# Masked graph attention block with feed-forward, then a graph-attention layer

A Trainium2 kernel in raw Bass, and a series of changes to it. Each change is traced through the code, then its result is given.

The kernel runs an attention block with a feed-forward part over the N rows of a graph, then a second graph-attention layer over the same edges, in NC chunks of 512 rows. Five engine programs stand under one `Block`; each finishes in a `tail`, and `ends` picks at run time whether a second pass comes first. In the tail TensorE writes fixed PSUM banks (`B_FF`, `B_OUT`, `B_TURN`, `B_HID`, `BANK_A`, `BANK_B`), ScalarE and VectorE drain them, GpSimd adds biases and folds edge counts, and SP moves masks, counts and sums between DRAM and SBUF. For each output chunk `degrees` sums the counts, `weights` forms the softmax weights, `add_parts` joins the neighbour sums, `project_sums` projects them, and `residual` and `finish` normalise and emit rows. Banks and shared tiles are handed over only by counting semaphores, such as `den_step` (four per chunk), `y_step` (six), `s_made` and `y_done` (two each).

## The inputs

The reference program's inputs, by name, type and shape:

~~~text
x: float32 [4096, 128]
adj: int32 [4096, 4096]
L0_gnn_w_qkv: float32 [128, 384]
L0_gnn_w_proj: float32 [128, 128]
L0_gnn_b_proj: float32 [128]
L0_gnn_w1: float32 [128, 512]
L0_gnn_b1: float32 [512]
L0_gnn_w2: float32 [512, 128]
L0_gnn_b2: float32 [128]
L0_gnn_g1: float32 [128]
L0_gnn_be1: float32 [128]
L0_gnn_g2: float32 [128]
L0_gnn_be2: float32 [128]
L1_gnn_Wt: float32 [64, 128]
L1_gnn_bt: float32 [64]
L1_gnn_Wa: float32 [1, 64]
L1_gnn_ba: float32 [1]
L1_gnn_Wp: float32 [128, 64]
L1_gnn_bp: float32 [128]
L1_gnn_gamma: float32 [128]
L1_gnn_beta: float32 [128]
~~~

## The kernel

This version passes the check below. Parts that the changes do not touch are left out, as marked.

~~~python
from contextlib import ExitStack
import concourse.bass as bass
from concourse import mybir
F32 = mybir.dt.float32
BF16 = mybir.dt.bfloat16
I32 = mybir.dt.int32
ALU = mybir.AluOpType
ACT = mybir.ActivationFunctionType
AX = mybir.AxisListType
ds = bass.ds
P = 128
D = 128
H, HD = 8, 16
HG = H // 2
CH = 512
SUB = CH // P
VW = HD + 1
RT = 32
FF = 512
HID = 64
UNIT = 2.0 ** 40
BIG = 2.0 ** 60
NEG = -9000000000000000.0
SAFE = 66.0
EPS = 1e-5
SLOTS = 6
LEAD = 4
MRING = 8
MGROUP = 4
MAHEAD = 4
PREP = 2 * CH // P
def gnn_kernel(nc, x, adj, adj_t, wq_rows, wk_rows, wv, w_proj, b_proj, w1, b1, w2, b2, g1, be1, g2, be2,
               Wt, wt_t, bt, Wa, ba, wp2, bp, gamma, beta, out):
    N = x.shape[0]
    NT, NC = N // P, N // CH
    TLS = 2 * NC * NT
    TILES = NC * NT
    GROUPS = TILES // MGROUP
    SCALE = float(HD) ** -0.5
    m_dram = nc.dram_tensor("mask_t", (NC, P, NT, CH), BF16).ap()
    a_dram = nc.dram_tensor("attn_t", (NC, P, 2, CH), F32).ap()
    inv_dram = nc.dram_tensor("inverse_t", (NC, H, CH), F32).ap()
    d_dram = nc.dram_tensor("counts_t", (NC, P, MGROUP, CH), BF16).ap()
    shift_dram = nc.dram_tensor("shift_t", (3 * H, N), BF16).ap()
    with ExitStack() as ctx:
        def sb(name, shape, dt):
            return ctx.enter_context(nc.sbuf_tensor(name, shape, dt))
        def sem(name):
            return ctx.enter_context(nc.semaphore(name))
# ... lines 50 to 70 left out
        ps = ctx.enter_context(nc.psum_tensor("ps", [P, 8, CH], F32))
# ... lines 72 to 167 left out
        hid, rest_h = wb(SUB, HID + 1), wb(SUB, HID)
        s_row, e1, e0, mx = wb(NT), wb(NT), wb(NT), wb(NT)
        b_sb, s_sb = wb(CH), wb(CH)
        x2c, y, y_out = wb(SUB, D), wb(SUB, D), [wb(SUB, D), wb(SUB, D)]
        csT, csum_w = wb(P), wb(D)
        ybn, ymv, yrs = wb(SUB, 6), wb(SUB, 2), wb(SUB)
        den, aw, ew = wb(SUB), wb(SUB), wb(SUB)
        counts_sb = [wb(MGROUP * CH // 2).bitcast(BF16).rearrange("p (t q) -> p t q", q=CH) for _ in range(2)]
        BANK_A, BANK_B = (0, 3), (1, 4)
        NM = FF // P
        HALF = NT // 2
        ERING = 5
        B_FF, B_OUT, B_ACC, B_TURN, B_HID, B_PROJ = 0, 2, 3, 5, 6, 7
        counted, counts_stored = sem("counted"), sem("counts_stored")
        counts_in = [sem("counts_in0"), sem("counts_in1")]
        tail_in = sem("tail_in")
        acc_in = [sem("acc_in0"), sem("acc_in1")]
# ... lines 185 to 187 left out
        xb_made = sem("xb_made")
        x1_made, bn2_made, mv2_made = sem("x1_made"), sem("bn2_made"), sem("mv2_made")
        eps2_added, rstd2_made, x1b_made = sem("eps2_added"), sem("rstd2_made"), sem("x1b_made")
        warmed = sem("warmed")
        h2_made, h2_turned, h2T_made = sem("h2_made"), sem("h2_turned"), sem("h2T_made")
        ff1_done, gelu_made, ff2_done = sem("ff1_done"), sem("gelu_made"), sem("ff2_done")
        x2_made, x2b_made, x2_turned, x2T_made = sem("x2_made"), sem("x2b_made"), sem("x2_turned"), sem("x2T_made")
        hid_done, hid_made, hsum_made = sem("hid_done"), sem("hid_made"), sem("hsum_made")
        h_hi_made, h_rest_made, h_mid_made, h_lo_made = (sem("h_hi_made"), sem("h_rest_made"), sem("h_mid_made"),
                                                         sem("h_lo_made"))
        hsum_zeroed = sem("hsum_zeroed")
        edges_in = [sem(f"edges_in{u}") for u in range(ERING)]
        edges_used = sem("edges_used")
        row_step, e_made = sem("row_step"), sem("e_made")
        cs_done, cs_copied, csw_done, csw_made = sem("cs_done"), sem("cs_copied"), sem("csw_done"), sem("csw_made")
        b_copied, s_made = sem("b_copied"), sem("s_made")
        folded, low_summed, deg_done = sem("folded"), sem("low_summed"), sem("deg_done")
        y_done = sem("y_done")
        den_step, x2c_made, y_step, scaled = sem("den_step"), sem("x2c_made"), sem("y_step"), sem("scaled")
        yr_added, yr_made = sem("yr_added"), sem("yr_made")
        out_made, out_stored = sem("out_made"), [sem("out_stored0"), sem("out_stored1")]
        turns = [0, 2, 1] + list(range(3, 2 * NC))
        def per_row(v, n=D):
            return v.rearrange("p (a d) -> p a d", a=1).to_broadcast([P, SUB, n])
        def by_tile(b, n=D):
            return ps[:, b, 0:SUB * n].rearrange("p (s d) -> p s d", s=SUB)
        def y_bank(s):
            b, at = (B_OUT, s * D) if s < 2 else (B_HID, P + (s - 2) * D)
            return ps[:, b, at:at + D]
        def proj_bank(c):
            return B_PROJ if c > 0 else B_FF + 1
        LOADED = 16 * 4
        def load_sums(sp, c):
            if c >= 2:
                sp.wait_ge(attT_made, c - 1)
                sp.wait_ge(xb_made, c - 1)
            for g in range(2):
                rows_of = a_dram[c, :, g, :].rearrange("(h r) n -> h r n", r=RT)
                sp.dma_start(outs[c % 2][g * HG * HD:(g + 1) * HG * HD, 0, :], rows_of[:, 0:HD, :])\
                    .then_inc(acc_in[c % 2], 16)
            sp.dma_start(outs[c % 2][:, 1, :], inv_dram[c].rearrange("h (a n) -> h a n", a=1).to_broadcast([H, HD, CH]))\
                .then_inc(acc_in[c % 2], 16)
            sp.dma_start(xr[c % 2][:, :, :], x[c * CH:(c + 1) * CH, :].rearrange("(s p) d -> p s d", p=P))\
                .then_inc(acc_in[c % 2], 16)
# ... lines 232 to 240 left out
        def store_inverse(sp, c):
            sp.wait_ge(inverted, c + 1)
            sp.dma_start(inv_dram[c % NC].rearrange("h (s n) -> (h s) n", s=HD), head_sums[:, :])\
                .then_inc(inverse_stored, 16)
        def invert(dve, c):
            dve.wait_ge(sums_in, 16 * H * (c + 1))
            nc.vector.reciprocal(head_sums[:, :], head_sums[:, :]).then_inc(inverted, 1)
        def load_edges(sp, i):
            if i >= ERING:
                sp.wait_ge(edges_used, i - ERING + 1)
            j, half = turns[i] // 2, turns[i] % 2
            sp.dma_start(edges[:, i % ERING, :, :], m_dram[j, :, half * HALF:(half + 1) * HALF, :])\
                .then_inc(edges_in[i % ERING], 16)
        def load_counts(sp, j):
            if j >= 2:
                sp.wait_ge(deg_done, j - 1)
            sp.dma_start(counts_sb[j % 2], d_dram[j, :, :, :]).then_inc(counts_in[j % 2], 16)
        def tail_parameters(sp):
            for dst, src in ((w1_sb, w1), (w2_sb[:, :, :], w2.rearrange("(m p) d -> p m d", p=P)),
                             (wp_sb, w_proj), (wp2_sb, wp2), (wt_aug[:, 0:HID], wt_t), (wt_raw[0:HID, :], Wt),
                             (wa_c[0:HID, :], Wa.rearrange("a b -> b a"))):
                sp.dma_start(dst, src).then_inc(tail_in, 16)
            for r, v in ((bproj_r, b_proj), (b2_r, b2), (bp_r, bp), (gamma_r, gamma), (beta_r, beta),
                         (bt_r[:, 0:HID], bt), (wa_r, Wa.rearrange("a b -> (a b)")), (ba_r, ba)):
                sp.dma_start(r, v.rearrange("(a n) -> a n", a=1).to_broadcast([P, v.shape[0]])).then_inc(tail_in, 16)
            for m in range(NM):
                sp.dma_start(b1_c[:, m:m + 1], b1[m * P:(m + 1) * P].rearrange("(p a) -> p a", a=1))\
                    .then_inc(tail_in, 16)
            for dst, src in ((g2_c, g2), (be2_c, be2)):
                sp.dma_start(dst, src.rearrange("(p a) -> p a", a=1)).then_inc(tail_in, 16)
        N_TAIL_IN = 16 * (17 + NM)
        def tail_sync(sp, R, store_counts):
            for u in range(2):
                sp.wait_ge(mask_stored[u], 16 * (GROUPS // 2) * R)
                sp.wait_ge(adj_loaded[u], 16 * (GROUPS // 2) * R)
            store_counts(NC * R - 1)
            sp.wait_ge(inverse_stored, 16 * (NC * R - 1))
            load_sums(sp, 0)
            load_sums(sp, 1)
            for g in range(2):
                sp.wait_ge(acc_copied[g], NC * R)
                sp.dma_start(a_dram[NC - 1, :, g, :], acc_sb[:, g, :]).then_inc(acc_stored, 16)
            load_sums(sp, 2)
            load_head_sums(sp, NC * R - 1)
            sp.wait_ge(scored, TLS * R)
            load_edges(sp, 0)
            load_sums(sp, 3)
            load_edges(sp, 1)
            load_sums(sp, 4)
            store_inverse(sp, NC * R - 1)
            load_sums(sp, 5)
            load_edges(sp, 2)
# ... lines 293 to 299 left out
            load_counts(sp, 1)
            for n in range(ERING, 2 * NC):
                load_edges(sp, n)
                if n % 2 == 1 and n // 2 < NC:
# ... lines 304 to 306 left out
        def tail_gpsimd(pool, R):
            pool.wait_ge(tail_in, N_TAIL_IN)
            pool.wait_ge(scored, TLS * R)
            def input_bias(c):
                pool.wait_ge(acc_in[c % 2], LOADED * (c // 2 + 1))
                if c >= 2:
                    pool.wait_ge(x1_made, c - 1)
                nc.gpsimd.tensor_tensor(xb[c % 2], xr[c % 2], per_row(bproj_r), ALU.add).then_inc(xb_made, 1)
            def root(c):
                pool.wait_ge(eps2_added, c + 1)
                nc.gpsimd.tensor_tensor(rstd2, rstd2, cols[:, 8:9].to_broadcast([P, SUB]), ALU.pow)\
                    .then_inc(rstd2_made, 1)
            def x1_bias(c):
                pool.wait_ge(x1_made, c + 1)
                if c == 0:
                    pool.wait_ge(h2_made, 1)
                elif c >= 2:
                    pool.wait_ge(x2_made, c - 1)
                nc.gpsimd.tensor_tensor(x1b[c % 2], x1[c % 2], per_row(b2_r), ALU.add).then_inc(x1b_made, 1)
            def x2_bias(c):
                pool.wait_ge(x2_made, c + 1)
                nc.gpsimd.tensor_tensor(x2_sb[:, c * SUB:(c + 1) * SUB, :], x2, per_row(bp_r), ALU.add)\
                    .then_inc(x2b_made, 1)
            def hidden_sum(c):
                pool.wait_ge(hid_made, c + 1)
                if c == 0:
                    pool.wait_ge(hsum_zeroed, 1)
                else:
                    pool.wait_ge(hsum_made, c)
                nc.gpsimd.tensor_tensor(hsum, hsum, hid[:, :, 0:HID], ALU.add).then_inc(hsum_made, 1)
            input_bias(0)
            nc.gpsimd.memset(onesf, 1.0)
            nc.gpsimd.memset(hsum, 0.0).then_inc(hsum_zeroed, 1)
            input_bias(1)
            root(0)
            x1_bias(0)
            for i in range(NC):
                if i + 1 < NC:
                    root(i + 1)
                    x1_bias(i + 1)
                if i + 2 < NC:
                    input_bias(i + 2)
                x2_bias(i)
                if i >= 1:
                    hidden_sum(i - 1)
            hidden_sum(NC - 1)
            def fold_counts(j):
                c = counts_sb[j % 2]
                pool.wait_ge(counts_in[j % 2], 16 * (j // 2 + 1))
                nc.gpsimd.tensor_tensor(c[:, 0:2, :], c[:, 0:2, :], c[:, 2:4, :], ALU.add).then_inc(folded, 1)
                pool.wait_ge(folded, 2 * j + 1)
                nc.gpsimd.tensor_tensor(c[:, 0, :], c[:, 0, :], c[:, 1, :], ALU.add).then_inc(folded, 1)
            fold_counts(0)
            fold_counts(1)
            for n in range(NC + 1):
                at = slice(0, SUB) if n < NC - 1 else slice(2 * (n - NC + 1), 2 * (n - NC + 1) + 2)
                pool.wait_ge(yr_added, n + 1)
                nc.gpsimd.tensor_tensor(yrs[:, at], yrs[:, at], cols[:, 8:9].to_broadcast([P, at.stop - at.start]),
                                        ALU.pow).then_inc(yr_made, 1)
                if n + 2 < NC:
                    fold_counts(n + 2)
        def tail_scalar(act, R):
            act.wait_ge(tail_in, N_TAIL_IN)
            nc.scalar.activation(small[:, 7, 0:1], cols[:, 9:10], ACT.Gelu_apprx_tanh).then_inc(warmed, 1)
            def turned_h2(c):
                act.wait_ge(h2_turned, c + 1)
                if c >= 1:
                    act.wait_ge(ff1_done, NM * c)
                nc.scalar.activation(h2T, ps[:, B_TURN, :], ACT.Identity, bias=be2_c, scale=g2_c)\
                    .then_inc(h2T_made, 1)
            def gelu(c, m):
                act.wait_ge(ff1_done, NM * c + m + 1)
                if c >= 1:
                    act.wait_ge(ff2_done, c)
                nc.scalar.activation(ff[:, m, :], ps[:, B_FF + m % 2, :], ACT.Gelu_apprx_tanh,
                                     bias=b1_c[:, m:m + 1]).then_inc(gelu_made, 1)
            def turned_x2(c):
                act.wait_ge(x2_turned, c + 1)
                if c >= 1:
                    act.wait_ge(hid_done, c)
                nc.scalar.activation(x2T, ps[:, B_HID, :], ACT.Copy).then_inc(x2T_made, 1)
            def hidden_high(c):
                act.wait_ge(hid_made, c + 1)
                nc.scalar.activation(h3[:, c * SUB:(c + 1) * SUB, 0:HID], hid[:, :, 0:HID], ACT.Copy)\
                    .then_inc(h_hi_made, 1)
            def hidden_middle(c):
                act.wait_ge(h_rest_made, c + 1)
                nc.scalar.activation(h3[:, c * SUB:(c + 1) * SUB, HID:2 * HID], rest_h, ACT.Copy)\
                    .then_inc(h_mid_made, 1)
            act.wait_ge(wa_made, 1)
            nc.scalar.activation(wt_aug[:, HID:HID + 1], ps[:, B_HID, 0:1], ACT.Copy).then_inc(wa_copied, 1)
            turned_h2(0)
            for i in range(NC):
# ... lines 400 to 418 left out
            def low_sums(j):
                act.wait_ge(low_summed, j + 1)
                if j > 0:
                    act.wait_ge(s_made, 2 * j)
                nc.scalar.activation(b_sb, ps[:, BANK_B[j % 2], :], ACT.Copy).then_inc(b_copied, 1)
            def store(j):
                for u in range(2):
                    at = j * CH + u * CH // 2
                    act.wait_ge(out_made, 2 * j + u + 1)
                    act.dma_start(out[at:at + CH // 2, :].rearrange("(s p) d -> p s d", p=P),
                                  y_out[j % 2][:, 2 * u:2 * u + 2, :]).then_inc(out_stored[j % 2], 16)
            for j in range(NC):
                low_sums(j)
                if j == 0:
                    act.wait_ge(cs_done, 1)
                    nc.scalar.activation(csT[0:HID, :], ps[0:HID, B_OUT, 0:P], ACT.Copy).then_inc(cs_copied, 1)
                    act.wait_ge(csw_done, 1)
                    nc.scalar.activation(csum_w, ps[:, B_OUT, P:2 * P], ACT.Copy).then_inc(csw_made, 1)
# ... lines 437 to 439 left out
        def tail_vector(dve, R, copy_acc):
# ... lines 441 to 443 left out
            dve.wait_ge(bt_step, 1)
            nc.vector.tensor_reduce(bt_r[:, HID:HID + 1], small[:, 0:4, :], AX.XY, ALU.add).then_inc(bt_step, 1)
            dve.wait_ge(bt_step, 2)
            nc.vector.tensor_tensor(bt_r[:, HID:HID + 1], bt_r[:, HID:HID + 1], ba_r, ALU.add).then_inc(bt_step, 1)
            def normalise_att(c):
                dve.wait_ge(acc_in[c % 2], LOADED * (c // 2 + 1))
                if c >= 2:
                    dve.wait_ge(projected, c - 1)
                nc.vector.tensor_tensor(attT[c % 2], outs[c % 2][:, 0, :], outs[c % 2][:, 1, :], ALU.mult)\
                    .then_inc(attT_made, 1)
            def first_sum(c):
                dve.wait_ge(projected, c + 1)
                dve.wait_ge(xb_made, c + 1)
                if c >= 2:
                    dve.wait_ge(x1b_made, c - 1)
                    dve.wait_ge(h2_made, c - 1)
                nc.vector.tensor_tensor(x1[c % 2], by_tile(proj_bank(c)), xb[c % 2], ALU.add).then_inc(x1_made, 1)
                dve.wait_ge(x1_made, c + 1)
                for s in range(SUB):
# ... lines 463 to 469 left out
                if c >= 1:
                    dve.wait_ge(h2_made, c)
                nc.vector.tensor_scalar(rstd2, mv2[:, :, 1], EPS, None, ALU.add).then_inc(eps2_added, 1)
            def normalise_x1(c):
                dve.wait_ge(rstd2_made, c + 1)
# ... lines 475 to 480 left out
            def second_sum(c):
                dve.wait_ge(ff2_done, c + 1)
                dve.wait_ge(x1b_made, c + 1)
                if c >= 1:
                    dve.wait_ge(x2_turned, c)
                    dve.wait_ge(x2b_made, c)
                nc.vector.tensor_tensor(x2, by_tile(B_OUT), x1b[c % 2], ALU.add).then_inc(x2_made, 1)
            def hidden(c):
                dve.wait_ge(hid_done, c + 1)
# ... lines 490 to 503 left out
            def hidden_low(c):
                at = slice(c * SUB, (c + 1) * SUB)
                dve.wait_ge(h_mid_made, c + 1)
                nc.vector.tensor_tensor(h3[:, at, 2 * HID:3 * HID], rest_h, h3[:, at, HID:2 * HID],
                                        ALU.subtract).then_inc(h_lo_made, 1)
# ... lines 509 to 529 left out
            hidden_low(NC - 2)
            hidden(NC - 1)
            hidden_parts(NC - 1)
            hidden_low(NC - 1)
            dve.wait_ge(h_lo_made, NC)
            nc.vector.tensor_scalar(mx, s_row, NEG, None, ALU.max).then_inc(row_step, 1)
            dve.wait_ge(row_step, 1)
            nc.vector.tensor_tensor(e1, s_row, mx, ALU.subtract)
            nc.vector.tensor_scalar(e0, mx, -1.0, NEG, ALU.mult, ALU.add).then_inc(row_step, 1)
            dve.wait_ge(e_made, 1)
            nc.vector.tensor_tensor(e1, e1, e0, ALU.subtract).then_inc(row_step, 1)
            dve.wait_ge(row_step, 3)
            def add_parts(j):
                for u in range(2):
                    at = slice(u * CH // 2, (u + 1) * CH // 2)
                    dve.wait_ge(b_copied, j + 1)
                    dve.wait_ge(edges_used, turns.index(2 * j + 1) + 1)
                    if j > 0:
                        dve.wait_ge(y_done, 2 * j - 1 + u)
                    nc.vector.tensor_tensor(s_sb[:, at], ps[:, BANK_A[j % 2], at], b_sb[:, at], ALU.add)\
                        .then_inc(s_made, 1)
            def weights(j):
                at = slice(j * SUB, (j + 1) * SUB)
                dve.wait_ge(deg_done, j + 1)
                if j > 0:
                    dve.wait_ge(y_step, 6 * j)
                nc.vector.tensor_tensor(den, ps[:, B_HID, 0:SUB], e1[:, at], ALU.mult).then_inc(den_step, 1)
                dve.wait_ge(den_step, 4 * j + 1)
                nc.vector.scalar_tensor_tensor(out=den, in0=e0[:, at], scalar=float(N), in1=den,
                                               op0=ALU.mult, op1=ALU.add).then_inc(den_step, 1)
                dve.wait_ge(den_step, 4 * j + 2)
                nc.vector.reciprocal(den, den).then_inc(den_step, 1)
                dve.wait_ge(den_step, 4 * j + 3)
                nc.vector.tensor_tensor(ew, e0[:, at], den, ALU.mult)
                nc.vector.tensor_tensor(aw, e1[:, at], den, ALU.mult).then_inc(den_step, 1)
                dve.wait_ge(den_step, 4 * j + 4)
                if j == 0:
                    dve.wait_ge(csw_made, 1)
                for s in range(SUB):
                    last = nc.vector.scalar_tensor_tensor(out=x2c[:, s, :], in0=csum_w, scalar=ew[:, s:s + 1],
                                                          in1=x2_sb[:, j * SUB + s, :], op0=ALU.mult, op1=ALU.add)
                last.then_inc(x2c_made, 1)
            def residual(j, u):
                dve.wait_ge(x2c_made, j + 1)
                dve.wait_ge(y_done, 2 * j + u + 1)
                if j > 0:
                    dve.wait_ge(out_made, 2 * j - 1 + u)
                for s in range(2 * u, 2 * u + 2):
                    last = nc.vector.scalar_tensor_tensor(out=y[:, s, :], in0=y_bank(s),
                                                          scalar=aw[:, s:s + 1], in1=x2c[:, s, :],
                                                          op0=ALU.mult, op1=ALU.add)
                last.then_inc(y_step, 1)
                dve.wait_ge(y_step, 6 * j + 3 * u + 1)
                for s in range(2 * u, 2 * u + 2):
                    last = nc.vector.bn_stats(ybn[:, s, :], y[:, s, :])
                last.then_inc(y_step, 1)
                dve.wait_ge(y_step, 6 * j + 3 * u + 2)
                for s in range(2 * u, 2 * u + 2):
                    last = nc.vector.bn_aggr(ymv[:, s, :], ybn[:, s, :])
                last.then_inc(y_step, 1)
            def add_eps(j, at):
                dve.wait_ge(y_step, 6 * j + 3 * (at.stop // 2))
                if j > 0:
                    dve.wait_ge(out_made, 2 * j)
                nc.vector.tensor_scalar(yrs[:, at], ymv[:, at, 1], EPS, None, ALU.add).then_inc(yr_added, 1)
            def finish(j, at, n):
                for s in range(at.start, at.stop):
                    last = nc.vector.scalar_tensor_tensor(out=y[:, s, :], in0=y[:, s, :], scalar=ymv[:, s, 0:1],
                                                          in1=gamma_r, op0=ALU.subtract, op1=ALU.mult)
                last.then_inc(scaled, 1)
                dve.wait_ge(scaled, n + 1)
                dve.wait_ge(yr_made, n + 1)
                if j > 1:
                    dve.wait_ge(out_stored[j % 2], 32 * (j // 2))
                for s in range(at.start, at.stop):
                    last = nc.vector.scalar_tensor_tensor(out=y_out[j % 2][:, s, :], in0=y[:, s, :], scalar=yrs[:, s:s + 1],
                                                          in1=beta_r, op0=ALU.mult, op1=ALU.add)
                    if s % 2 == 1:
                        last.then_inc(out_made, 1)
            for j in range(NC):
                weights(j)
                add_parts(j)
                if j + 1 < NC:
                    residual(j, 0)
                    residual(j, 1)
                    add_eps(j, slice(0, SUB))
                    finish(j, slice(0, SUB), j)
                else:
                    for u in range(2):
                        residual(j, u)
                        add_eps(j, slice(2 * u, 2 * u + 2))
                    for u in range(2):
                        finish(j, slice(2 * u, 2 * u + 2), j + u)
        def tail_tensor(pe, R, products):
            pe.wait_ge(tail_in, N_TAIL_IN)
            def project(c):
                pe.wait_ge(attT_made, c + 1)
                if c >= 1:
                    pe.wait_ge(x1_made, c)
                else:
                    pe.wait_ge(opened, TLS * R)
                    pe.wait_ge(premasked, 2 * TLS * R)
                if c == 1:
                    pe.wait_ge(acc_copied[1], NC * R)
                for s in range(SUB):
                    last = nc.tensor.matmul(ps[:, proj_bank(c), s * D:(s + 1) * D], attT[c % 2][:, s * P:(s + 1) * P],
                                            wp_sb, start=True, stop=True)
                last.then_inc(projected, 1)
            def turn_h2(c):
                pe.wait_ge(h2_made, c + 1)
                if c >= 1:
                    pe.wait_ge(h2T_made, c)
                for s in range(SUB):
                    last = nc.tensor.transpose(ps[:, B_TURN, s * P:(s + 1) * P], h2[:, s, :], identf[:, :])
                last.then_inc(h2_turned, 1)
            def turn_x2(c):
                pe.wait_ge(x2_made, c + 1)
                if c >= 1:
                    pe.wait_ge(hid_made, c)
                else:
                    pe.wait_ge(wa_copied, 1)
                for s in range(SUB):
                    last = nc.tensor.transpose(ps[:, B_HID, s * P:(s + 1) * P], x2[:, s, :], identf[:, :])
                last.then_inc(x2_turned, 1)
            def ff1(c, ms):
# ... lines 655 to 670 left out
            def hidden(c):
                pe.wait_ge(x2T_made, c + 1)
                for s in range(SUB):
                    last = nc.tensor.matmul(ps[:, B_HID, s * (HID + 1):(s + 1) * (HID + 1)],
                                            x2T[:, s * P:(s + 1) * P], wt_aug[:, 0:HID + 1], start=True, stop=True)
                last.then_inc(hid_done, 1)
# ... lines 677 to 685 left out
            for i in range(NC):
# ... lines 687 to 694 left out
                if i >= 1:
                    hidden(i - 1)
            def sums_low(i):
                n = turns[i]
                j, half = n // 2, n % 2
                pe.wait_ge(edges_in[i % ERING], 16 * (i // ERING + 1))
                if half == 0 and j >= 2:
                    pe.wait_ge(b_copied, j - 1)
                for t in range(half * HALF, (half + 1) * HALF):
                    r = (t % 2) * HID
                    last = nc.tensor.matmul(ps[r:r + HID, BANK_B[j % 2], :], h3[:, t, 2 * HID:3 * HID],
                                            edges[:, i % ERING, t % HALF, :], start=t < 2, stop=t >= NT - 2)
                if half == 1:
                    last.then_inc(low_summed, 1)
            def sums_high(i):
                n = turns[i]
                j, half = n // 2, n % 2
                if half == 0 and j >= 2:
                    pe.wait_ge(s_made, 2 * j - 2)
                for t in range(half * HALF, (half + 1) * HALF):
                    last = nc.tensor.matmul(ps[:, BANK_A[j % 2], :], h3[:, t, 0:2 * HID],
                                            edges[:, i % ERING, t % HALF, :], start=t == 0, stop=t == NT - 1)
                last.then_inc(edges_used, 1)
            def column_sums():
                pe.wait_ge(hsum_made, NC)
                pe.wait_ge(x2_made, NC)
                for s in range(SUB):
                    last = nc.tensor.matmul(ps[0:HID, B_OUT, 0:P], hsum[:, s, :], onesf,
                                            start=s == 0, stop=s == SUB - 1)
                last.then_inc(cs_done, 1)
            def project_columns():
                pe.wait_ge(cs_copied, 1)
                nc.tensor.matmul(ps[:, B_OUT, P:2 * P], csT[0:HID, :], wp2_sb[0:HID, :], start=True, stop=True)\
                    .then_inc(csw_done, 1)
            def degrees(j):
                pe.wait_ge(folded, 2 * j + 2)
                if j > 0:
                    pe.wait_ge(y_step, 6 * j - 2)
                for s in range(SUB):
                    last = nc.tensor.matmul(ps[:, B_HID, s:s + 1], counts_sb[j % 2][:, 0, s * P:(s + 1) * P],
                                            one_col[:, 0:1], start=True, stop=True)
                last.then_inc(deg_done, 1)
            def project_sums(j):
                for u in range(2):
                    pe.wait_ge(s_made, 2 * j + u + 1)
                    if u == 1:
                        pe.wait_ge(den_step, 4 * j + 1)
                    elif j == 0:
                        pe.wait_ge(csw_made, 1)
                    else:
                        pe.wait_ge(y_step, 6 * j - 5)
                    for s in range(2 * u, 2 * u + 2):
                        last = nc.tensor.matmul(y_bank(s), s_sb[:, s * P:(s + 1) * P], wp2_sb,
                                                start=True, stop=True)
                    last.then_inc(y_done, 1)
            pe.wait_ge(h_lo_made, NC // 2)
            pe.wait_ge(gelu_made, NM * NC)
            pe.wait_ge(x1_made, NC)
            sums_low(0)
            turn_x2(NC - 1)
            sums_high(0)
            hidden(NC - 1)
            sums_low(1)
            sums_high(1)
            pe.wait_ge(h_lo_made, NC)
            sums_low(2)
            column_sums()
            degrees(0)
            sums_high(2)
            project_columns()
            sums_low(3)
            project_sums(0)
            degrees(1)
            sums_high(3)
            for j in range(2, NC):
                sums_low(2 * j)
                project_sums(j - 1)
                sums_high(2 * j)
                sums_low(2 * j + 1)
                degrees(j)
                sums_high(2 * j + 1)
            project_sums(NC - 1)
        block = ctx.enter_context(nc.Block())
        gm_used = [0]
        def gm_part(n):
            gm_used[0] += n
            return pool_words[:, gm_used[0] - n:gm_used[0]]
        gm_adj = gm_part(N).bitcast(I32)
        gm_mask = gm_part(N // 2).bitcast(BF16)
        gm_s = gm_part(N)
        gm_q = gm_part(6 * P // 2).bitcast(BF16).rearrange("p (g i q) -> p g i q", g=2, i=3)
        gm_c = gm_part(2 * H).rearrange("p (a h) -> p a h", h=H)
        gm_c3 = gm_part(2 * H).bitcast(BF16)[:, 0:3 * H].rearrange("p (a h) -> p a h", h=H)
        gm_ct = gm_part(P // 2).bitcast(BF16)
# ... lines 789 to 814 left out
        def maximum_none(eng):
            eng.sem_inc(settled, 1)
        def maximum_vector(dve):
            nc.vector.memset(q_shift[:, :, :], 0.0).then_inc(gm_zeroed, 1)
            dve.sem_inc(gm_maxed, 1)
            with dve.Fori(0, NT) as T:
# ... lines 821 to 826 left out
                for h in range(H):
                    dve.wait_ge(gm_scored, T * H + h + 1)
                    dve.wait_ge(gm_maxed, T * H + h + 1)
                    nc.vector.tensor_tensor(gm_s, ps[:, 0:NC, :].rearrange("p b n -> p (b n)"), gm_mask,
                                            ALU.add).then_inc(gm_masked, 1)
                    dve.wait_ge(gm_masked, T * H + h + 1)
                    nc.vector.tensor_reduce(gm_c[:, 0, h:h + 1], gm_s, AX.X, ALU.max, negate=True)\
# ... lines 834 to 864 left out
        def settle(eng):
            eng.sem_inc(settled, 1)
        def rows(hh):
            return slice(RT * hh, RT * hh + RT)
        BOUND_STEP = 2 * NT + 8 * 4 * NC + 16
# ... lines 870 to 881 left out
        def bank(k, hh):
            return (first_bank[k] + hh) % 6
        def pair_bank(k, u):
            return (first_bank[k] + HG + u) % 6
        def ends(eng, tail, second):
            eng.wait_ge(flag_made, 4)
            small_scores = eng.value_load(flag[0:1, 0:1], min_val=0, max_val=1)
            with eng.If(small_scores > 0):
                tail(eng, 1)
            with eng.Else():
                second(eng)
                tail(eng, 2)
        def all_reach(eng, signal):
            eng.drain().then_inc(signal, 1)
            eng.wait_ge(signal, 5)
            settle(eng)
        @block.sync
        def _(sp):
            def load_x(j):
                if j >= 3:
                    sp.wait_ge(xn_made, j - 2)
                sp.dma_start(x_sb[:, j % 3, :, :],
                             x[j * CH:(j + 1) * CH, :].rearrange("(s p) d -> p s d", p=P)).then_inc(x_in[j], 16)
            def load_adj(G):
                if G >= 2:
                    sp.wait_ge(mask_made, MGROUP * (G - 1))
                c, t = G * MGROUP // NT % NC, G * MGROUP % NT
                sp.dma_start(adj_in[:, G % 2, :, :], adj_t[c, :, t:t + MGROUP, :]).then_inc(adj_loaded[G % 2], 16)
            def store_mask(G):
                sp.wait_ge(mask_made, MGROUP * (G + 1))
                c, t, at = G * MGROUP // NT % NC, G * MGROUP % NT, (G % 2) * MGROUP
                sp.dma_start(m_dram[c, :, t:t + MGROUP, :], m01[:, at:at + MGROUP, :])\
                    .then_inc(mask_stored[G % 2], 16)
            def store_counts(c):
                sp.wait_ge(counted, 16 * (NT // MGROUP) * (c + 1))
                sp.dma_start(d_dram[c % NC, :, :, :], counts[:, :, :]).then_inc(counts_stored, 16)
            def store_acc(c):
                for g in range(2):
                    sp.wait_ge(acc_copied[g], c + 1)
                    sp.dma_start(a_dram[c % NC, :, g, :], acc_sb[:, g, :]).then_inc(acc_stored, 16)
# ... lines 922 to 975 left out
            def tail(sp, R):
                tail_sync(sp, R, store_counts)
            ends(sp, tail, second)
        @block.gpsimd
        def _(pool):
# ... lines 981 to 1011 left out
            def query_low(j, g):
                at = slice(j * CH, j * CH + CH)
                pool.wait_ge(q_mid_made, 2 * j + g + 1)
                nc.gpsimd.tensor_tensor(q_pack[:, g, 2, at], rest_q[:, g, :], q_pack[:, g, 1, at], ALU.subtract)\
                    .then_inc(q_lo_made[g], 1)
            def square(j, i):
# ... lines 1018 to 1023 left out
                if j == 0:
                    nc.gpsimd.tensor_tensor(sq_sum[:, i, :], hi, hi, ALU.mult).then_inc(sq_made, 1)
                else:
                    pool.wait_ge(summed, 4 * (j - 1) + i)
                    nc.gpsimd.tensor_tensor(sq, hi, hi, ALU.mult).then_inc(sq_made, 1)
            def add_square(j, i):
                pool.wait_ge(sq_made, 4 * j + i + 1)
                nc.gpsimd.tensor_tensor(sq_sum[:, i, :], sq_sum[:, i, :], sq, ALU.add).then_inc(summed, 1)
            norm_steps = [(square, 0, i) for i in range(4)]
            norm_steps += [(f, j, i) for j in range(1, NC) for i in range(4) for f in (square, add_square)]
# ... lines 1034 to 1046 left out
            def make_mask(X):
                G = X // MGROUP
# ... lines 1049 to 1056 left out
            def post_mask(k):
                pr = probs[:, k % SLOTS, 0, 0:CH]
                pool.wait_ge(opened, k + 1)
                pool.wait_ge(mask_made, k // 2 + 1)
                nc.gpsimd.tensor_tensor(pr, pr, m01[:, (k // 2) % MRING, :], ALU.mult).then_inc(postmasked, 1)
            root(0)
            root(1)
# ... lines 1064 to 1126 left out
            def query_high(j):
                at = slice(j * CH, j * CH + CH)
                for g in range(2):
                    b = 4 + g if j == 0 else pair_bank(PREP * (j - 1) + 5, g)
                    act.wait_ge(q_done, 2 * j + g + 1)
                    nc.scalar.activation(q_pack[:, g, 0, at], ps[:, b, :], ACT.Copy).then_inc(q_hi_made, 1)
            def key_middle(j):
                at = slice(j * CH, j * CH + CH)
                for g in range(2):
                    act.wait_ge(k_rest_made, 2 * j + g + 1)
                    nc.scalar.activation(k_pack[:, g, 0, at], rest_k[:, g, :], ACT.Copy).then_inc(k_mid_made, 1)
            def query_middle(j):
                at = slice(j * CH, j * CH + CH)
                for g in range(2):
                    act.wait_ge(q_rest_made, 2 * j + g + 1)
                    nc.scalar.activation(q_pack[:, g, 1, at], rest_q[:, g, :], ACT.Copy).then_inc(q_mid_made, 1)
            def values(j):
                act.wait_ge(v_done, j + 1)
                nc.scalar.activation(
                    v_sb[:, j * SUB:(j + 1) * SUB, :].rearrange("p s (h k) -> p s h k", k=VW)[:, :, :, 0:HD],
                    ps[:, pair_bank(PREP * j, 1), :].rearrange("p (s h k) -> p s h k", s=SUB, h=H), ACT.Copy)\
                    .then_inc(v_made, 1)
            def exp_direct(k):
                act.wait_ge(scored, k + 1)
                if k >= SLOTS:
                    act.wait_ge(pv_done, k - SLOTS + 1)
                nc.scalar.activation(probs[:, k % SLOTS, 0, 0:CH], ps[:, bank(k, 0), :], ACT.Exp, scale=UNIT)\
                    .then_inc(opened, 1)
            def exp_rest(k):
                pr = probs[:, k % SLOTS, :, :].rearrange("p a n -> p (a n)")[:, CH:HG * CH]
                act.wait_ge(premasked, 2 * k + 2)
                nc.scalar.activation(pr, pr, ACT.Exp, scale=UNIT).then_inc(exped, 1)
# ... lines 1159 to 1194 left out
        def _(dve):
# ... lines 1196 to 1240 left out
            def key_low(j, g):
                at = slice(j * CH, j * CH + CH)
                dve.wait_ge(k_mid_made, 2 * j + g + 1)
                nc.vector.scalar_tensor_tensor(out=k_pack[:, g, 1, at], in0=k_pack[:, g, 0, at],
                                               scalar=cols[:, 3:4], in1=rest_k[:, g, :],
                                               op0=ALU.mult, op1=ALU.add).then_inc(k_lo_made, 1)
            def pre_mask(k, hh, n):
                b = bank(k, hh)
# ... lines 1249 to 1272 left out
            def largest_norms(k):
                dve.wait_ge(norms_done, 1)
                nc.vector.tensor_reduce(small[:, 2, 0:1], ps[:, pair_bank(k, 0), :], AX.X, ALU.max)\
                    .then_inc(bound_step, 1)
# ... lines 1277 to 1297 left out
            dve.wait_ge(params_in, 80)
            nc.vector.tensor_scalar(wq_sb, wq_sb, SCALE / UNIT, None, ALU.mult).then_inc(w_scaled, 1)
            statistics(1)
            normalise(1)
# ... lines 1302 to 1331 left out
            def tail(dve, R):
                tail_vector(dve, R, copy_acc)
            ends(dve, tail, second)
        @block.tensor
        def _(pe):
            pe.wait_ge(const_made, 1)
            def turn_x(j, b):
                pe.wait_ge(xn_made, j + 1)
                for s in range(SUB):
                    last = nc.tensor.transpose(ps[:, b, s * P:(s + 1) * P], xn[:, j % 2, s, :], identf[:, :])
                last.then_inc(xT_done, 1)
            def project_keys(j, banks):
                pe.wait_ge(hT_made, j + 1)
                for g in range(2):
                    nc.tensor.matmul(ps[:, banks[g], :], wk_sb[:, g, :], hT[:, j % 2, :], start=True, stop=True)\
                        .then_inc(k_done, 1)
            def project_queries(j, banks):
                for g in range(2):
                    nc.tensor.matmul(ps[:, banks[g], :], wq_sb[:, g, :], hT[:, j % 2, :], start=True, stop=True)\
                        .then_inc(q_done, 1)
            def project_v(j, b):
                for s in range(SUB):
                    last = nc.tensor.matmul(ps[:, b, s * D:(s + 1) * D], hT[:, j % 2, s * P:(s + 1) * P], wv_sb,
                                            start=True, stop=True)
                last.then_inc(v_done, 1)
# ... lines 1357 to 1363 left out
            def turn_bounds(b):
                pe.wait_ge(bound_step, 1)
                nc.tensor.transpose(ps[0:1, b, 0:P], small[:, 2, 0:1], identf[:, :]).then_inc(bound_turned, 1)
            def pair(k):
                kind, j = pair_after[k]
# ... lines 1369 to 1397 left out
            def clear():
                for g in range(2):
                    nc.tensor.matmul(ps[:, 6 + g, :], zeros[:, :], low_big[0:1, :], start=True, stop=True)
# ... lines 1401 to 1470 left out
            def tail(pe, R):
                tail_tensor(pe, R, products)
            ends(pe, tail, second)
_INS = ["x", "adj", "adj_t", "wq_rows", "wk_rows", "wv", "L0_gnn_w_proj", "L0_gnn_b_proj", "L0_gnn_w1", "L0_gnn_b1",
        "L0_gnn_w2", "L0_gnn_b2", "L0_gnn_g1", "L0_gnn_be1", "L0_gnn_g2", "L0_gnn_be2", "L1_gnn_Wt", "wt_t",
        "L1_gnn_bt", "L1_gnn_Wa", "L1_gnn_ba", "wp2", "L1_gnn_bp", "L1_gnn_gamma", "L1_gnn_beta"]
def kernel(**inputs):
# ... lines 1478 to 1493 left out
    args = [nc.dram_tensor(name, a.shape, mybir.dt.from_np(a.dtype), kind="ExternalInput").ap()
            for name, a in arrays.items()]
    out = nc.dram_tensor("out_0", arrays["in_x"].shape, F32, kind="ExternalOutput").ap()
# ... lines 1497 to 1499 left out
~~~

## The check

Each version is built for the chip and then run in the instruction-level simulator with its race detector on. The run must end, and the outputs must be finite and agree with the reference within bounds. A version can fail by a data race (a PSUM bank conflict among them), a semaphore race, a deadlock, NaN or inf, wrong values, a read of memory that it has not written, or a refusal by the build. The simulator fills memory that was never written with NaN and refuses most reads of bytes that still belong to an earlier tile.

## Change 1, to the kernel above

~~~diff
--- before.py
+++ after.py
@@ -273,10 +273,10 @@
             for u in range(2):
                 sp.wait_ge(mask_stored[u], 16 * (GROUPS // 2) * R)
                 sp.wait_ge(adj_loaded[u], 16 * (GROUPS // 2) * R)
-            store_counts(NC * R - 1)
             sp.wait_ge(inverse_stored, 16 * (NC * R - 1))
             load_sums(sp, 0)
             load_sums(sp, 1)
+            store_counts(NC * R - 1)
             for g in range(2):
                 sp.wait_ge(acc_copied[g], NC * R)
                 sp.dma_start(a_dram[NC - 1, :, g, :], acc_sb[:, g, :]).then_inc(acc_stored, 16)
@@ -334,6 +334,12 @@
                 else:
                     pool.wait_ge(hsum_made, c)
                 nc.gpsimd.tensor_tensor(hsum, hsum, hid[:, :, 0:HID], ALU.add).then_inc(hsum_made, 1)
+            def fold_counts(j):
+                c = counts_sb[j % 2]
+                pool.wait_ge(counts_in[j % 2], 16 * (j // 2 + 1))
+                nc.gpsimd.tensor_tensor(c[:, 0:2, :], c[:, 0:2, :], c[:, 2:4, :], ALU.add).then_inc(folded, 1)
+                pool.wait_ge(folded, 2 * j + 1)
+                nc.gpsimd.tensor_tensor(c[:, 0, :], c[:, 0, :], c[:, 1, :], ALU.add).then_inc(folded, 1)
             input_bias(0)
             nc.gpsimd.memset(onesf, 1.0)
             nc.gpsimd.memset(hsum, 0.0).then_inc(hsum_zeroed, 1)
@@ -346,17 +352,12 @@
                     x1_bias(i + 1)
                 if i + 2 < NC:
                     input_bias(i + 2)
+                if i == NC - 1:
+                    fold_counts(0)
                 x2_bias(i)
                 if i >= 1:
                     hidden_sum(i - 1)
             hidden_sum(NC - 1)
-            def fold_counts(j):
-                c = counts_sb[j % 2]
-                pool.wait_ge(counts_in[j % 2], 16 * (j // 2 + 1))
-                nc.gpsimd.tensor_tensor(c[:, 0:2, :], c[:, 0:2, :], c[:, 2:4, :], ALU.add).then_inc(folded, 1)
-                pool.wait_ge(folded, 2 * j + 1)
-                nc.gpsimd.tensor_tensor(c[:, 0, :], c[:, 0, :], c[:, 1, :], ALU.add).then_inc(folded, 1)
-            fold_counts(0)
             fold_counts(1)
             for n in range(NC + 1):
                 at = slice(0, SUB) if n < NC - 1 else slice(2 * (n - NC + 1), 2 * (n - NC + 1) + 2)
@@ -553,7 +554,7 @@
                 dve.wait_ge(deg_done, j + 1)
                 if j > 0:
                     dve.wait_ge(y_step, 6 * j)
-                nc.vector.tensor_tensor(den, ps[:, B_HID, 0:SUB], e1[:, at], ALU.mult).then_inc(den_step, 1)
+                nc.vector.tensor_tensor(den, ps[:, B_TURN, 0:SUB], e1[:, at], ALU.mult).then_inc(den_step, 1)
                 dve.wait_ge(den_step, 4 * j + 1)
                 nc.vector.scalar_tensor_tensor(out=den, in0=e0[:, at], scalar=float(N), in1=den,
                                                op0=ALU.mult, op1=ALU.add).then_inc(den_step, 1)
@@ -729,9 +730,9 @@
             def degrees(j):
                 pe.wait_ge(folded, 2 * j + 2)
                 if j > 0:
-                    pe.wait_ge(y_step, 6 * j - 2)
-                for s in range(SUB):
-                    last = nc.tensor.matmul(ps[:, B_HID, s:s + 1], counts_sb[j % 2][:, 0, s * P:(s + 1) * P],
+                    pe.wait_ge(den_step, 4 * j - 3)
+                for s in range(SUB):
+                    last = nc.tensor.matmul(ps[:, B_TURN, s:s + 1], counts_sb[j % 2][:, 0, s * P:(s + 1) * P],
                                             one_col[:, 0:1], start=True, stop=True)
                 last.then_inc(deg_done, 1)
             def project_sums(j):
~~~

The change stores the last `counts` after `load_sums` 0 and 1, folds the first counts inside GpSimd's chunk loop, and moves the degree sums from bank `B_HID` to `B_TURN` with a `den_step` wait. Two things are to be checked: whether `counts` still holds its values when the later `store_counts` reads them, and whether every earlier use of `B_TURN` has ended when `degrees` writes it.

`store_counts(NC * R - 1)` waits for `counted` at `16 * (NT // MGROUP) * (c + 1)`, the total over all NC * R chunks, and then reads `counts[:, :, :]`. Ahead of it on SP now stand the `inverse_stored` wait and two `load_sums` calls, whose DMAs write `outs` and `xr`. In the kernel above the same loads followed the store with no wait on `counts_stored`, and the Trainium skill's page on DMA says one queue does not order two DMAs. That kernel passes the race detector, and `counts` is a tensor of its own while `outs` and `xr` are carved from `adj_in`; loads and store share no bytes, and `counts` is intact.

`turn_h2` writes `B_TURN` and `turned_h2` reads it into `h2T`, the input of `ff1`. TensorE waits for `gelu_made` at `NM * NC` before `sums_low(0)`. The last `gelu` needs the `ff1` of chunk NC - 1, hence `turned_h2(NC - 1)`, so every read precedes `degrees(0)`. For j > 0, `den_step` at `4 * j - 3` is raised by the instruction of `weights(j - 1)` that reads `B_TURN`. The `y_step` wait that `degrees` loses also kept `B_HID` clear of `residual(j - 1, 1)`; `project_sums(j)` still waits for `den_step` at `4 * j + 1` before it writes there, and `weights(j)` raises that value after its own `y_step` wait at `6 * j`. `fold_counts(0)` follows all NC `input_bias` calls, so no `xb_made` wait depends on it.

Verdict: it passes the check.

Result: the version passed the check.

## Change 2, on top of change 1

~~~diff
--- before.py
+++ after.py
@@ -732,7 +732,7 @@
                 if j > 0:
                     pe.wait_ge(den_step, 4 * j - 3)
                 for s in range(SUB):
-                    last = nc.tensor.matmul(ps[:, B_TURN, s:s + 1], counts_sb[j % 2][:, 0, s * P:(s + 1) * P],
+                    last = nc.tensor.matmul(ps[:, B_HID, s:s + 1], counts_sb[j % 2][:, 0, s * P:(s + 1) * P],
                                             one_col[:, 0:1], start=True, stop=True)
                 last.then_inc(deg_done, 1)
             def project_sums(j):
~~~

The change makes the matmuls of `degrees` write bank `B_HID` instead of `B_TURN`, and leaves `weights` and all waits as they are. Two things are to be checked: whether the `den_step` wait in `degrees` keeps its writes clear of `residual`'s reads of `B_HID`, and whether the bank that `weights` reads into `den` holds the sums that `degrees` wrote.

`project_sums(0)` writes `y_bank(2)` and `y_bank(3)`, columns 128 to 383 of `B_HID`, and brings `y_done` to 2, on which `residual(0, 1)` starts reading them. TensorE's next call is `degrees(1)`. It waits for `folded` at 4 and `den_step` at 4 * 1 - 3 = 1. `fold_counts(1)` stands before GpSimd's first `yr_added` wait, and `den_step` 1 comes from the first instruction of `weights(0)`, long before `residual(0, 1)`; `project_sums(0)` has already waited for it. Neither value says that the reads have ended.

The matmuls of `degrees(1)` therefore write columns 0 to 3 of `B_HID` while VectorE may be reading from column 128. The Trainium skill's page on PSUM counts two engines on one bank and quadrant as a collision even at disjoint columns.

`weights` still reads `ps[:, B_TURN, 0:SUB]`, which holds what `turn_h2` left and not the degrees, so `den` is wrong from chunk 0. That second fault shows in the output values; the unordered accesses to `B_HID` are met first, during the run.

Verdict: it fails with a data race.

Result: the version failed with a data race.

~~~text
PsumBankConflict: PSUM bank conflict (core 0): DVE READ(ps) and the earlier PE WRITE(ps) both use PSUM bank 6, partitions 0-31, and nothing orders them: the earlier instruction is PE instruction #8713 and engine DVE is only synchronized with PE instructions through #8709. Two engines may not access one 2048-byte PSUM bank within the same 32-partition quadrant at the same time, reads included and whether or not their bytes overlap (here partitions 0-127 on PE and 0-127 on DVE): the bank is one single-ported RAM per partition and the hardware does not arbitrate. On trn2 the NEFF runs to completion and NRT reports TRAINIUM_NC_ERROR_TYPE_PSUM_COLLISION (NRT_EXEC_COMPLETED_WITH_ERR, code 1004), a colliding read can return corrupted data and a colliding Activation or DVE write is mostly dropped; measured for every pairing of a PE write, an Activation read or write and a DVE read or write in one block, clean across quadrants and across banks. Order the two with a semaphore wait, or put them on different banks. (neuron-cc's scheduler fences such pairs, in a pass concourse does not run; Tile serializes the accesses to each PSUM bank.)
[cut]
~~~

## Change 3, on top of change 1

~~~diff
--- before.py
+++ after.py
@@ -273,6 +273,7 @@
             for u in range(2):
                 sp.wait_ge(mask_stored[u], 16 * (GROUPS // 2) * R)
                 sp.wait_ge(adj_loaded[u], 16 * (GROUPS // 2) * R)
+            store_counts(NC * R - 1)
             sp.wait_ge(inverse_stored, 16 * (NC * R - 1))
             load_sums(sp, 0)
             load_sums(sp, 1)
@@ -738,8 +739,8 @@
             def project_sums(j):
                 for u in range(2):
                     pe.wait_ge(s_made, 2 * j + u + 1)
-                    if u == 1:
-                        pe.wait_ge(den_step, 4 * j + 1)
+                    if u == 1 and j > 0:
+                        pe.wait_ge(y_step, 6 * j - 2)
                     elif j == 0:
                         pe.wait_ge(csw_made, 1)
                     else:
~~~

The change issues `store_counts(NC * R - 1)` before `load_sums` as well as after it, and replaces the `den_step` wait in `project_sums` by `y_step`, or `csw_made` for chunk 0. Two things are to be checked: whether both stores to `d_dram` are complete before `load_counts` reads that chunk, and whether `B_HID` is free when the second half of `project_sums` writes it.

Both calls of `store_counts` pass c = NC * R - 1, so each copies `counts[:, :, :]` to the same rows, `d_dram[NC - 1, :, :, :]` of `counts_t`, and adds 16 to `counts_stored`. Between them on SP stand the `inverse_stored` wait, which counts the completions of other DMAs, and `load_sums` 0 and 1, which for c < 2 contain no wait. The second call's own wait, on `counted`, was already met for the first. Nothing there waits for `counts_stored` to show the first store landed. The Trainium skill's page on DMA says that descriptors of one queue start in order, yet a later write may finish before an earlier one. The two writes of the same bytes are thus unordered before any `load_counts` of that chunk.

`B_HID` is in order: `y_step` at `6 * j - 2` is the first increment of `residual(j - 1, 1)`, after its reads of that bank.

Both stores carry the same finished counts, so a chip would keep the same bytes whichever lands last. The race detector still rejects the unordered second write to `counts_t`.

Verdict: it fails with a data race.

Result: the version failed with a data race.

~~~text
RaceCondition: Single-core race (core 0)
WRITE(counts_t) without proper synchronization with prior op WRITE(counts_t) that updates counts_stored to 128, but this WRITE only waited on counts_stored >= 112. Both are SDMA packets (numbered per (queue, engine) ring, over the whole run, in the order their producers registered them): prior is packets on HWDGE queue of SP (qSPDynamicHW) engines 0,1,2,3,4,5,6,7,8,9,10,11,12,13,14,15 (#246 on engine 0); current is packets on HWDGE queue of SP (qSPDynamicHW) engines 0,1,2,3,4,5,6,7,8,9,10,11,12,13,14,15 (#255 on engine 0): same ring (engine 0), but no packet from #246 up to (not including) #25 [cut]
[cut]
~~~

## Change 4, to the kernel above

~~~diff
--- before.py
+++ after.py
@@ -737,8 +737,8 @@
             def project_sums(j):
                 for u in range(2):
                     pe.wait_ge(s_made, 2 * j + u + 1)
-                    if u == 1:
-                        pe.wait_ge(den_step, 4 * j + 1)
+                    if u == 1 and j > 0:
+                        pe.wait_ge(y_step, 6 * j - 2)
                     elif j == 0:
                         pe.wait_ge(csw_made, 1)
                     else:
~~~

The change replaces the `den_step` wait before the second half of `project_sums` by a `y_step` wait, or by `csw_made` for chunk 0. Two things are to be checked: whether `weights(j)` has read the degrees in `B_HID` before `y_bank(2)` is written there, and whether `residual(j - 1, 1)` has read `y_bank(2)` and `y_bank(3)` once `y_step` reaches `6 * j - 2`.

`degrees(j)` writes columns 0 to 3 of `B_HID`, and the first instruction of `weights(j)` reads them and raises `den_step` to 4 * j + 1. VectorE itself then executes `dve.wait_ge(den_step, 4 * j + 1)`, so nothing after that line runs until the read has ended. `add_parts(j)` comes later on VectorE, and its second half raises `s_made` to 2 * j + 2. `project_sums(j)` with u = 1 still waits for `s_made` at 2 * j + u + 1 = 2 * j + 2 before it writes `y_bank(2)`, so the degrees have been read.

`y_step` takes six increments a chunk, three in each `residual` call. `residual(j - 1, 0)` ends at 6 * j - 3. The next increment, 6 * j - 2, sits on the last `scalar_tensor_tensor` of `residual(j - 1, 1)`, the pair with s = 2 and 3 that reads `y_bank(2)` and `y_bank(3)`, in a strict FIFO queue. For j = 0 no `residual` has run; `weights(0)` was the last reader of `B_HID`, and `s_made` at 2 covers it. The bank is free at each write.

Verdict: it passes the check.

Result: the version passed the check.

## Change 5, on top of change 1

~~~diff
--- before.py
+++ after.py
@@ -738,8 +738,8 @@
             def project_sums(j):
                 for u in range(2):
                     pe.wait_ge(s_made, 2 * j + u + 1)
-                    if u == 1:
-                        pe.wait_ge(den_step, 4 * j + 1)
+                    if u == 1 and j > 0:
+                        pe.wait_ge(y_step, 6 * j - 2)
                     elif j == 0:
                         pe.wait_ge(csw_made, 1)
                     else:
~~~

The change replaces the `den_step` wait before the second half of `project_sums` by a `y_step` wait, or by `csw_made` for chunk 0, with the degrees in `B_TURN`. Two things are to be checked: whether `y_step` at `6 * j - 2` means that `residual(j - 1, 1)` has read its `B_HID` columns, and whether `B_HID`'s earlier readers have finished when chunk 0 writes it.

Each `residual` call raises `y_step` three times: after the products, after `bn_stats` and after `bn_aggr`. `residual(j - 1, 0)` leaves it at 6 * (j - 1) + 3 = 6 * j - 3. `residual(j - 1, 1)` adds its first on the last `scalar_tensor_tensor`, s = 3, whose `in0` is `y_bank(3)`; s = 2 with `y_bank(2)` precedes it in VectorE's strict FIFO queue. So 6 * j - 2 means that both reads of `B_HID` have ended. `weights` takes its degrees from `B_TURN` and does not read `B_HID`.

Chunk 0 falls to the branch with `csw_made`. Earlier, ScalarE's `turned_x2(NC - 1)` read `B_HID`, and TensorE's `hidden(NC - 1)` waits for its `x2T_made` at NC. VectorE's `hidden(NC - 1)` drained the bank into `hid` and raised `hid_made` to NC. GpSimd's `hidden_sum(NC - 1)` waits for that value, and `column_sums`, ahead of `project_sums(0)` on TensorE, waits for `hsum_made` at NC. `project_columns` is also issued earlier, so `csw_made` can arrive. Chunk 0 finds the bank free.

Verdict: it passes the check.

Result: the version passed the check.
